# A change to a kernel

A Trainium2 kernel in Tile. Each change is traced through the code before it is run; then its result is given, and at the end why.

## The kernel

This version passes the check below. Parts that the changes do not touch are left out, as marked.

~~~python
from contextlib import ExitStack
import concourse.bass as bass
import concourse.tile as tile
from concourse import mybir
from concourse.masks import make_identity
# ... lines 6 to 11 stand in the diff
AF = mybir.ActivationFunctionType
ALU = mybir.AluOpType
AX = mybir.AxisListType
PSUM = bass.MemoryType.PSUM
P = 128
NEG = -1.0e30
BIG = 3.0e38
# ... lines 19 to 24 stand in the diff
    N, D = a["x"].shape
    (E,) = a["src"].shape
    NB = N // P
    KC = D // P
    HD = D // 2
    NCH = E // P
    R3, R4 = a["L1_gnn_W1"].shape[0], a["L2_gnn_W1"].shape[0]
    H0, H1 = a["L0_gnn_a_src1"].shape[0], a["L1_gnn_q1"].shape[1]
    assert N == 512 and D == 768 and E % P == 0 and H1 == 4
# ... lines 34 to 42 stand in the diff
    turn = [0]
    def evacuate(dst, src):
        turn[0] += 1
        if turn[0] % 2:
# ... lines 47 to 53 stand in the diff
            t = wpool.tile([P, KC // 2, D], F32, tag="w", name=f"{name}_{j}")
            nc.sync.dma_start(t, rows[:, j * (KC // 2) : (j + 1) * (KC // 2), :])
            blocks += [t[:, c, :] for c in range(KC // 2)]
        return blocks
    def row_on_all(pool, v, name, tag, bufs=None):
# ... lines 59 to 65 stand in the diff
            e = setup.tile([P, NCH], I32, tag=name, name=f"{name}_i")
            nc.scalar.dma_start(e, a[name].rearrange("(p c) -> p c", p=P))
            edges[name] = const.tile([P, NCH], F32, tag=name, name=f"{name}_f")
            nc.vector.tensor_copy(edges[name], e)
        nc.sync.dma_start(x, a["x"].rearrange("(b p) d -> p b d", p=P))
        nkeys = max(R3, R4) * N
        keys_i = setup.tile([P, nkeys], I32, tag="keys", name="keys_i")
# ... lines 73 to 75 left out
        ident = const.tile([P, P], F32, tag="ident", name="ident")
        make_identity(nc, ident)
        eps = const.tile([P, 1], F32, tag="eps", name="eps")
        nc.vector.memset(eps, LN_EPS)
        ones = const.tile([P, 1], F32, tag="ones", name="ones")
# ... lines 81 to 83 left out
        brow = setup.tile([nrows, P], F32, tag="brow", name="brow")
        first, at = {}, 0
# ... lines 86 to 94 left out
    def bias_column(name, c):
        return bcols[:, first[name] + c : first[name] + c + 1]
# ... lines 97 to 103 left out
    def count_edges(pool, key, r):
        banks = [bank(f"cnt_{key}_{r}_{b}") for b in range(NB)]
        for c in range(NCH):
            hot_d = pool.tile([P, N], F16, tag="hot_d", name=f"hot_d_{key}_{r}_{c}")
            nc.vector.tensor_scalar(
                hot_d, keys[:, :N], edges["dst"][:, c : c + 1], None, op0=ALU.is_equal
            )
            hot_s = pool.tile([P, N], F16, tag="hot_s", name=f"hot_s_{key}_{r}_{c}")
            nc.vector.tensor_scalar(
                hot_s, keys[:, r * N : (r + 1) * N], edges[key][:, c : c + 1], None,
                op0=ALU.is_equal,
            )
            for b in range(NB):
                nc.tensor.matmul(
                    banks[b], hot_d[:, b * P : (b + 1) * P], hot_s,
                    start=(c == 0), stop=(c == NCH - 1),
                )
        return banks
    def transpose_nodes(dst, rows, b, name):
        for j in range(2):
            pt = bank(f"{name}_t{b}_{j}")
            for i in range(KC // 2):
                c = j * (KC // 2) + i
                nc.tensor.transpose(
                    pt[:, i * P : (i + 1) * P], rows[:, c * P : (c + 1) * P], ident
                )
            evacuate(
                dst[:, j * (KC // 2) : (j + 1) * (KC // 2), b * P : (b + 1) * P],
                pt[:, :HD].rearrange("p (c n) -> p c n", n=P),
            )
    def project(xT, w, b, name):
        halves = []
        for j in range(2):
            ph = bank(f"{name}_{b}_{j}")
            for k in range(KC):
                nc.tensor.matmul(
                    ph[:, :HD], xT[:, k, b * P : (b + 1) * P], w[k][:, j * HD : (j + 1) * HD],
                    start=(k == 0), stop=(k == KC - 1),
# ... lines 142 to 148 stand in the diff
        up = tmp.tile([P, N], F32, tag="elu_r", name=f"{name}_r")
        nc.scalar.activation(up, ps, AF.Relu, bias=bias)
        nc.vector.scalar_tensor_tensor(dst, ex, -1.0, up, op0=ALU.add, op1=ALU.add)
    def softmax_weights(z, mask, cnt, name):
        nc.vector.scalar_tensor_tensor(z, z, SLOPE, z, op0=ALU.mult, op1=ALU.max)
        nmax = small.tile([P, 1], F32, tag="nmax", name=f"{name}_nmax")
        nc.vector.tensor_tensor_reduce(
            out=z, in0=z, in1=mask, scale=-1.0, scalar=BIG,
            op0=ALU.add, op1=ALU.min, accum_out=nmax,
        )
        nc.scalar.activation(z, z, AF.Exp, bias=nmax, scale=-1.0)
        den = small.tile([P, 1], F32, tag="den", name=f"{name}_den")
        nc.vector.tensor_tensor_reduce(
            out=z, in0=z, in1=cnt, scale=1.0, scalar=SOFT_EPS,
            op0=ALU.mult, op1=ALU.add, accum_out=den,
        )
        nc.vector.reciprocal(den, den)
        nc.vector.tensor_scalar_mul(z, z, den)
    def transpose_weights(dst, z, b, nk, name):
        for g in range(nk // NB):
            pt = bank(f"{name}_{b}_{g}")
            for i in range(NB):
                k = g * NB + i
                nc.tensor.transpose(pt[:, i * P : (i + 1) * P], z[:, k * P : (k + 1) * P], ident)
            evacuate(
# ... lines 174 to 202 stand in the diff
                po = bank(f"{name}_o{b}_{j}")
                sl = slice(j * HD, (j + 1) * HD)
                for k in range(nk):
                    nc.tensor.matmul(
# ... lines 207 to 217 stand in the diff
            dst, packed, DIGIT * k, (1 << DIGIT) - 1,
            op0=ALU.logical_shift_right, op1=ALU.bitwise_and,
        )
    with tc.tile_pool(name="pack", bufs=1) as pack, tc.tile_pool(name="hotp", bufs=4) as hot:
        pairs = {1: (9, 1), 2: (65, 1), 3: (513, 1), 4: (241, 17), 5: (331, 99)}
        t3, t4 = types["edge_type_3"], types["edge_type_4"]
        jj = pack.tile([P, NCH], F32, tag="jj", name="jj")
        low = pack.tile([P, NCH], F32, tag="low", name="low")
        term = pack.tile([P, NCH], F32, tag="term", name="term")
        fac = [pack.tile([P, NCH], F32, tag=f"fac{i}", name=f"fac{i}") for i in range(2)]
        nc.vector.scalar_tensor_tensor(jj, t4, 3.0, t3, op0=ALU.add, op1=ALU.subtract)
        nc.vector.tensor_scalar(term, t4, float(R4 - 1), None, op0=ALU.is_lt)
        nc.vector.tensor_tensor(jj, jj, term, op=ALU.mult)
        nc.vector.tensor_scalar(term, t3, 2.0, 56.0, op0=ALU.is_equal, op1=ALU.mult)
        nc.vector.tensor_scalar(low, t3, 1.0, 7.0, op0=ALU.is_ge, op1=ALU.mult)
# ... lines 233 to 243 left out
        banks = [bank(f"pk_{b}") for b in range(NB)]
        for c in range(NCH):
            cc = slice(c, c + 1)
            hot_d = hot.tile([P, N], F16, tag="hot_d", name=f"hot_d_{c}")
            nc.vector.tensor_scalar(
                hot_d, keys[:, :N], edges["dst"][:, cc], fac[0][:, cc],
                op0=ALU.is_equal, op1=ALU.mult,
            )
            hot_s = hot.tile([P, N], F16, tag="hot_s", name=f"hot_s_{c}")
            nc.vector.tensor_scalar(
                hot_s, keys[:, :N], edges["src"][:, cc], fac[1][:, cc],
                op0=ALU.is_equal, op1=ALU.mult,
            )
            for b in range(NB):
                nc.tensor.matmul(
                    banks[b], hot_d[:, b * P : (b + 1) * P], hot_s,
# ... lines 260 to 268 stand in the diff
        total = pack.tile([P, NB, N], F32, tag="total", name="total")
        nc.vector.tensor_add(total, d[0], d[1])
        nc.vector.tensor_add(total, total, d[2])
        seen = pack.tile([P, 2], F32, tag="seen", name="seen")
        flat = total.rearrange("p b n -> p (b n)")
        nc.vector.tensor_reduce(seen[:, 0:1], flat, axis=AX.X, op=ALU.add)
        nc.vector.tensor_reduce(seen[:, 1:2], flat, axis=AX.X, op=ALU.max)
        nc.vector.tensor_scalar(
            seen[:, 1:2], seen[:, 1:2], float((1 << DIGIT) - 1), MANY, op0=ALU.is_gt, op1=ALU.mult
        )
        nc.vector.tensor_add(seen[:, 0:1], seen[:, 0:1], seen[:, 1:2])
        pf = bank("pf")
# ... lines 281 to 286 stand in the diff
        xT = node.tile([P, KC, N], F32, tag="xT", name="xT_0")
        for b in range(NB):
            transpose_nodes(xT, x[:, b, :], b, "x0")
        if fits:
            with tc.tile_pool(name="dig3", bufs=2) as work:
                packed = work.tile([P, NB, N], I32, tag="packed", name="packed3", bufs=1)
                nc.sync.dma_start(packed, packed_store)
                for r in range(R3):
                    d = work.tile([P, NB, N], I32, tag="d", name=f"d3_{r}")
                    digit(d, packed, r)
                    nc.scalar.copy(c3[:, :, r, :], d)
        else:
            with tc.tile_pool(name="hot3", bufs=4) as hot:
                for r in range(R3):
# ... lines 301 to 307 left out
        with (
            tc.tile_pool(name="l0", bufs=1) as l0,
            tc.tile_pool(name="l0_h", bufs=7) as hpool,
            tc.tile_pool(name="l0_w", bufs=2) as work,
        ):
# ... lines 313 to 316 left out
            h2 = [l0.tile([P, D], F32, tag=f"h2_{b}", name=f"h2_{b}") for b in range(NB)]
# ... lines 318 to 329 left out
            def weights(cols, name):
# ... lines 331 to 336 left out
                for b in range(NB):
                    z = work.tile([P, N], F32, tag="z", name=f"{name}_z{b}", bufs=5)
                    nc.scalar.activation(z, pk, AF.Identity, bias=cols[:, 1, b : b + 1])
                    softmax_weights(z, mask[:, b, :], ctot[:, b, :], f"{name}_{b}")
                    zs.append(z)
                return zs
            def transposed(zs, name):
                wT = work.tile([P, NB, N], F32, tag="wT", name=f"{name}_wT")
                for b in range(NB):
                    transpose_weights(wT, zs[b], b, NB, f"{name}_wt")
                return wT
            class Head:
                def __init__(self, i):
                    self.i, self.name = i, f"g{i}"
# ... lines 351 to 357 stand in the diff
                    h = hpool.tile([P, D], F32, tag="h", name=f"{self.name}_h{b}")
                    for j, ph in enumerate(project(xT, self.w, b, f"{self.name}_p")):
                        evacuate(h[:, j * HD : (j + 1) * HD], ph[:, :HD])
                    self.h.append(h)
                    score_columns(self.cols, self.rows, h, b, self.name)
                def score(self):
                    self.z = weights(self.cols, self.name)
                def aggregate(self):
                    wT = transposed(self.z, self.name)
                    self.y = []
                    for c in range(KC):
                        po = bank(f"{self.name}_o{c}")
                        for k in range(NB):
                            nc.tensor.matmul(
                                po, self.h[k][:, c * P : (c + 1) * P], wT[:, k, :],
# ... lines 373 to 382 stand in the diff
                            ph = bank(f"{self.name}_s{b}_{j}")
                            for k in range(KC):
                                nc.tensor.matmul(
                                    ph[:, :HD], self.y[k][:, b * P : (b + 1) * P], w[k][:, sl],
                                    start=(k == 0), stop=(k == KC - 1),
                                )
                            if self.i == 0:
                                evacuate(h2[b][:, sl], ph[:, :HD])
                            else:
                                nc.vector.tensor_add(h2[b][:, sl], h2[b][:, sl], ph[:, :HD])
# ... lines 393 to 395 left out
            for i in range(H0):
# ... lines 397 to 403 left out
                head.aggregate()
                if after:
                    after.project(3)
                head.second()
                head = after
            rows2 = attention_rows(a["L0_gnn_a_src2"][0], a["L0_gnn_a_dst2"][0], "g_last")
            cols2 = small.tile([P, 2, NB], F32, tag="cols", name="g_last_cols")
            for b in range(NB):
                score_columns(cols2, rows2, h2[b], b, "g_last")
# ... lines 413 to 419 stand in the diff
        with (
            tc.tile_pool(name="l1", bufs=1) as l1,
            tc.tile_pool(name="l1_w", bufs=2) as work,
        ):
            xr = [l1.tile([P, NB, D], F32, tag=f"xr{r}", name=f"xr{r}") for r in range(R3)]
            def typed_nodes(xT, w, q, k, heads, name):
                qk = l1.tile([P, KC, 2 * heads], F32, tag=f"qk{heads}", name=f"{name}_qk")
                nc.gpsimd.dma_start(qk[:, :, :heads], q.rearrange("(c p) h -> p c h", p=P))
                nc.gpsimd.dma_start(qk[:, :, heads:], k.rearrange("(c p) h -> p c h", p=P))
                cols = l1.tile([P, R3, NB, 2 * heads], F32, tag=f"cols{heads}", name=f"{name}_cols")
                def columns(r, b):
                    rT = work.tile([P, KC, P], F32, tag="rT", name=f"{name}_rT{r}_{b}")
                    transpose_nodes(rT, xr[r][:, b, :], 0, f"{name}_{r}_{b}")
                    pc = bank(f"{name}_c{r}_{b}")
                    for c in range(KC):
                        nc.tensor.matmul(
                            pc[:, : 2 * heads], rT[:, c, :], qk[:, c, :],
                            start=(c == 0), stop=(c == KC - 1),
                        )
# ... lines 439 to 445 stand in the diff
                        if late:
                            columns(*late)
                        late = r, b
                columns(*late)
                return cols
            def weights(cols, heads, h, name):
                keys_on_all = work.tile([P, R3, N], F32, tag="kk", name=f"{name}_kk", bufs=1)
                for r in range(R3):
                    pk = bank(f"{name}_k{r}")
                    for b in range(NB):
                        nc.tensor.transpose(
                            pk[:, b * P : (b + 1) * P],
                            cols[:, r, b, heads + h : heads + h + 1].to_broadcast([P, P]), ident,
# ... lines 459 to 461 left out
                for b in range(NB):
                    z = work.tile([P, R3 * N], F32, tag="z", name=f"{name}_z{b}", bufs=3)
                    for r in range(R3):
                        nc.scalar.activation(
                            z[:, r * N : (r + 1) * N], keys_on_all[:, r, :], AF.Identity,
                            bias=cols[:, r, b, h : h + 1],
                        )
                    cnt = c3[:, b].rearrange("p r n -> p (r n)")
# ... lines 470 to 474 left out
            def transposed(zs, name):
                wT = work.tile([P, NK, N], F32, tag="wT", name=f"{name}_wT", bufs=1)
# ... lines 477 to 479 left out
            cols = typed_nodes(xT, a["L1_gnn_W1"], a["L1_gnn_q1"], a["L1_gnn_k1"], H1, "r1")
            xT = node.tile([P, KC, N], F32, tag="xT", name="xT_1b")
            open_banks = {}
            def aggregate(h, wT):
                lo, hi = h * (D // H1), (h + 1) * (D // H1)
                while lo < hi:
                    c, p0 = divmod(lo, P)
                    m = min(P - p0, hi - lo)
                    if c not in open_banks:
                        open_banks[c] = bank(f"r1_o{c}")
                    for k in range(NK):
                        r, b = divmod(k, NB)
                        nc.tensor.matmul(
                            open_banks[c][p0 : p0 + m, :], xr[r][:, b, lo : lo + m], wT[:, k, :],
# ... lines 494 to 500 stand in the diff
                zs = weights(cols, H1, h + 1, f"r1_{h + 1}") if h + 1 < H1 else None
                aggregate(h, wT)
                if zs:
# ... lines 504 to 515 stand in the diff
        all_types(adj)
        for b in range(NB):
            diag = adj[:, b, b * P : (b + 1) * P]
            nc.vector.tensor_add(diag, diag, ident)
        c3_stack.close()
        with ExitStack() as l2_stack:
            l2_m = l2_stack.enter_context(tc.tile_pool(name="l2_m", bufs=1))
            mT = l2_m.tile([P, R4, NB, N], F32, tag="mT", name="mT")
            with tc.tile_pool(name="cnt4", bufs=2) as work, tc.tile_pool(name="hot4", bufs=4) as hot:
                def mean_matrix(r, cnt):
                    deg = small.tile([P, NB], F32, tag="deg", name=f"deg{r}")
                    nc.vector.tensor_reduce(deg, cnt, axis=AX.X, op=ALU.add)
                    nc.vector.tensor_scalar_max(deg, deg, 1.0)
                    nc.vector.reciprocal(deg, deg)
                    for b in range(NB):
                        nc.vector.tensor_scalar_mul(cnt[:, b, :], cnt[:, b, :], deg[:, b : b + 1])
# ... lines 532 to 557 stand in the diff
                mean_matrix(*late)
            l2 = l2_stack.enter_context(tc.tile_pool(name="l2", bufs=1))
# ... lines 560 to 566 stand in the diff
                            evacuate(hr[:, b, j * HD : (j + 1) * HD], ph[:, :HD])
                    h.append(hr)
                return h
            NK4 = R4 * NB
            cur = xT
# ... lines 572 to 578 stand in the diff
                    cs = slice(c * P, (c + 1) * P)
                    for k in range(KC):
                        nc.tensor.matmul(po, root[k][:, cs], cur[:, k, :], start=(k == 0), stop=False)
                    for k in range(NK4):
                        r, b = divmod(k, NB)
                        nc.tensor.matmul(
                            po, h[r][:, b, cs], mT[:, r, b, :], start=False, stop=(k == NK4 - 1)
                        )
                    nc.scalar.activation(
                        new[:, c, :], po, AF.Relu, bias=bias_column(f"L2_gnn_b{i}", c)
# ... lines 589 to 602 stand in the diff
            nc.scalar.activation(dinv, dinv, AF.Sqrt)
            nc.vector.reciprocal(dinv, dinv)
            for b in range(NB):
# ... lines 606 to 612 stand in the diff
                        nc.vector.tensor_scalar_mul(
                            h[:, b, j * HD : (j + 1) * HD], ph[:, :HD], dinv[:, b : b + 1]
                        )
                return h
            h = scaled_nodes(xT, a["L3_gnn_W1"], "d1")
            for b in range(NB):
                transpose_weights(aT, adj[:, b, :], b, NB, "at")
            yT = l3.tile([P, KC, N], F32, tag="yT", name="d_yT")
            for c in range(KC):
                po = bank(f"d1_o{c}")
                for k in range(NB):
                    nc.tensor.matmul(
                        po, h[:, k, c * P : (c + 1) * P], aT[:, k, :],
                        start=(k == 0), stop=(k == NB - 1),
                    )
# ... lines 628 to 639 stand in the diff
    with cmp.Else():
        layers(False)
_INS = [
    "x", "src", "dst", "edge_type_3", "edge_type_4",
    "L0_gnn_W1", "L0_gnn_a_src1", "L0_gnn_a_dst1", "L0_gnn_b1",
    "L0_gnn_W2", "L0_gnn_a_src2", "L0_gnn_a_dst2", "L0_gnn_b2",
    "L1_gnn_W1", "L1_gnn_q1", "L1_gnn_k1", "L1_gnn_b1",
# ... lines 647 to 649 left out
    "L2_gnn_W3", "L2_gnn_root3", "L2_gnn_b3",
    "L3_gnn_W1", "L3_gnn_b1", "L3_gnn_W2", "L3_gnn_b2",
# ... lines 652 to 676 left out
~~~

## The check

Each version is built for the chip and then run in the instruction-level simulator with its race detector on. The run must end, and the outputs must be finite and agree with the reference within bounds. A version can fail by a data race, a semaphore race, a deadlock, NaN or inf, wrong values, a read of memory that it has not written, or a refusal by the build. The simulator fills memory that was never written with NaN and refuses most reads of bytes that still belong to an earlier tile. Tile gives a tile its slot at its first write; tiles of one tag take their slots in the order in which the code first writes them, while other ready work may be reordered; a deadlock over slots is found when the kernel is built.

## Change 1, to the kernel above

~~~diff
--- before.py
+++ after.py
@@ -6,6 +6,7 @@
 from concourse._compat import with_exitstack
 F32 = mybir.dt.float32
 F16 = mybir.dt.float16
+F32R = mybir.dt.float32r
 I32 = mybir.dt.int32
 DIGIT = 3
 MANY = 16384.0
@@ -19,6 +20,8 @@
 SOFT_EPS = 1e-16
 LN_EPS = 1e-5
 SLOPE = 0.2
+ROUND = 1.0 - 2.0**-13
+SPLIT = 4096.0
 @with_exitstack
 def gnn_stack_kernel(ctx: ExitStack, tc: tile.TileContext, a: dict, out: bass.AP):
     nc = tc.nc
@@ -34,9 +37,7 @@
     assert R3 == 3 and R4 == 4 and E < MANY
     const = ctx.enter_context(tc.tile_pool(name="const", bufs=1))
     small = ctx.enter_context(tc.tile_pool(name="small", bufs=4))
-    wpool = ctx.enter_context(tc.tile_pool(name="weights", bufs=4))
-    node = ctx.enter_context(tc.tile_pool(name="node", bufs=1))
-    tmp = ctx.enter_context(tc.tile_pool(name="tmp", bufs=2))
+    xpool = ctx.enter_context(tc.tile_pool(name="xpool", bufs=1))
     psum = ctx.enter_context(tc.tile_pool(name="psum", bufs=8, space=PSUM))
     def bank(name):
         return psum.tile([P, 512], F32, tag="bank", name=name)
@@ -47,7 +48,7 @@
             nc.scalar.copy(dst, src)
         else:
             nc.vector.tensor_copy(dst, src)
-    def load_weight(w, name):
+    def load_weight(w, name, wpool):
         rows = w.rearrange("(c p) f -> p c f", p=P)
         blocks = []
         for j in range(2):
@@ -59,7 +60,7 @@
         t = pool.tile([P, D], F32, tag=tag, name=name, bufs=bufs)
         nc.gpsimd.dma_start(t, bass.AP(tensor=v.tensor, offset=v.offset, ap=[[0, P], [1, D]]))
         return t
-    x = node.tile([P, NB, D], F32, tag="x", name="x")
+    x = xpool.tile([P, NB, D], F32, tag="x", name="x")
     edges = {}
     with tc.tile_pool(name="setup", bufs=1) as setup:
         for name in ("src", "dst", "edge_type_3", "edge_type_4"):
@@ -142,7 +143,7 @@
                 )
             halves.append(ph)
         return halves
-    def elu(dst, ps, bias, name):
+    def elu(tmp, dst, ps, bias, name):
         ex = tmp.tile([P, N], F32, tag="elu_e", name=f"{name}_e")
         nc.vector.tensor_scalar(ex, ps, bias, 0.0, op0=ALU.add, op1=ALU.min)
         nc.scalar.activation(ex, ex, AF.Exp)
@@ -174,29 +175,30 @@
                 dst[:, g * NB : (g + 1) * NB, b * P : (b + 1) * P],
                 pt.rearrange("p (k n) -> p k n", n=P),
             )
-    def residual_with_bias(bias):
+    def residual_with_bias(tmp, bias):
         brow = row_on_all(tmp, bias, "bias_row", "row", bufs=1)
         for b in range(NB):
             nc.gpsimd.tensor_tensor(x[:, b, :], x[:, b, :], brow, op=ALU.add)
-    def add_and_norm(halves, b, name):
+    def add_and_norm(tmp, halves, b, name):
         y = tmp.tile([P, D], F32, tag="y", name=f"{name}_y{b}")
+        norm(x[:, b, :], y, halves, x[:, b, :], b, name)
+    def norm(dst, y, halves, res, b, name):
         stats = small.tile([P, 2, 6], F32, tag="stats", name=f"{name}_stats{b}")
         for j in range(2):
             half = y[:, j * HD : (j + 1) * HD]
-            nc.vector.tensor_tensor(
-                half, halves[j][:, :HD], x[:, b, j * HD : (j + 1) * HD], op=ALU.add
-            )
+            if halves:
+                nc.vector.tensor_tensor(
+                    half, halves[j][:, :HD], res[:, j * HD : (j + 1) * HD], op=ALU.add
+                )
             nc.vector.bn_stats(stats[:, j, :], half)
         mv = small.tile([P, 2], F32, tag="mv", name=f"{name}_mv{b}")
         nc.vector.bn_aggr(mv, stats)
         rstd = small.tile([P, 1], F32, tag="rstd", name=f"{name}_rstd{b}")
         nc.scalar.activation(rstd, mv[:, 1:2], AF.Sqrt, bias=eps)
         nc.vector.reciprocal(rstd, rstd)
-        nc.vector.tensor_scalar(
-            x[:, b, :], y, mv[:, 0:1], rstd, op0=ALU.subtract, op1=ALU.mult
-        )
-    def row_layer_end(lhs, rhs, nk, bias, name, extra=None, nextT=None):
-        residual_with_bias(bias)
+        nc.vector.tensor_scalar(dst, y, mv[:, 0:1], rstd, op0=ALU.subtract, op1=ALU.mult)
+    def row_layer_end(tmp, lhs, rhs, nk, bias, name, nextT=None):
+        residual_with_bias(tmp, bias)
         for b in range(NB):
             halves = []
             for j in range(2):
@@ -207,11 +209,12 @@
                         po[:, :HD], lhs(k, b), rhs(k)[:, sl], start=(k == 0), stop=(k == nk - 1)
                     )
                 halves.append(po)
-            add_and_norm(halves, b, name)
+            add_and_norm(tmp, halves, b, name)
             if nextT is not None:
                 transpose_nodes(nextT, x[:, b, :], b, f"{name}_x")
     dram = ctx.enter_context(tc.tile_pool(name="dram", bufs=1, space=bass.MemoryType.DRAM))
     packed_store = dram.tile([P, NB, N], I32, tag="packed", name="packed_store")
+    packedT_store = dram.tile([P, NB, N], I32, tag="packedT", name="packedT_store")
     flag = const.tile([1, 1], I32, tag="flag", name="flag")
     def digit(dst, packed, k):
         nc.vector.tensor_scalar(
@@ -260,9 +263,20 @@
                     start=(c == 0), stop=(c == NCH - 1),
                 )
         packed = pack.tile([P, NB, N], I32, tag="packed", name="packed")
+        packed_f = pack.tile([P, NB, N], F32, tag="packed_f", name="packed_f")
         for b in range(NB):
-            evacuate(packed[:, b, :], banks[b])
+            nc.vector.tensor_copy(packed[:, b, :], banks[b])
+            nc.scalar.copy(packed_f[:, b, :], banks[b])
         nc.sync.dma_start(packed_store, packed)
+        packedT = pack.tile([P, NB, N], I32, tag="packedT", name="packedT")
+        for k in range(NB):
+            pt = bank(f"pkt_{k}")
+            for b in range(NB):
+                nc.tensor.transpose(
+                    pt[:, b * P : (b + 1) * P], packed_f[:, b, k * P : (k + 1) * P], ident
+                )
+            nc.scalar.copy(packedT[:, k, :], pt)
+        nc.sync.dma_start(packedT_store, packedT)
         d = [pack.tile([P, NB, N], I32, tag=f"d{r}", name=f"d{r}") for r in range(R3)]
         for r in range(R3):
             digit(d[r], packed, r)
@@ -281,6 +295,10 @@
         nc.tensor.matmul(pf[:1, :1], seen[:, 0:1], ones, start=True, stop=True)
         nc.vector.tensor_copy(flag, pf[:1, :1])
     def layers(fits):
+        arm = ExitStack()
+        wpool = arm.enter_context(tc.tile_pool(name="weights", bufs=4))
+        node = arm.enter_context(tc.tile_pool(name="node", bufs=1))
+        tmp = arm.enter_context(tc.tile_pool(name="tmp", bufs=2))
         c3_stack = ExitStack()
         c3_pool = c3_stack.enter_context(tc.tile_pool(name="counts3", bufs=1, side="right"))
         c3 = c3_pool.tile([P, NB, R3, N], F32, tag="c3", name="c3")
@@ -351,7 +369,7 @@
                     self.rows = attention_rows(
                         a["L0_gnn_a_src1"][i], a["L0_gnn_a_dst1"][i], self.name
                     )
-                    self.w = load_weight(a["L0_gnn_W1"][:, i * D : (i + 1) * D], f"{self.name}_w1")
+                    self.w = load_weight(a["L0_gnn_W1"][:, i * D : (i + 1) * D], f"{self.name}_w1", wpool)
                     self.cols = small.tile([P, 2, NB], F32, tag="cols", name=f"{self.name}_cols")
                     self.h = []
                 def project(self, b):
@@ -373,10 +391,10 @@
                                 start=(k == 0), stop=(k == NB - 1),
                             )
                         y = work.tile([P, N], F32, tag="y1", name=f"{self.name}_y{c}", bufs=7)
-                        elu(y, po, bias_column("L0_gnn_b1", self.i * KC + c), f"{self.name}_elu{c}")
+                        elu(tmp, y, po, bias_column("L0_gnn_b1", self.i * KC + c), f"{self.name}_elu{c}")
                         self.y.append(y)
                 def second(self):
-                    w = load_weight(a["L0_gnn_W2"][self.i * D : (self.i + 1) * D, :], f"{self.name}_w2")
+                    w = load_weight(a["L0_gnn_W2"][self.i * D : (self.i + 1) * D, :], f"{self.name}_w2", wpool)
                     for b in range(NB):
                         for j in range(2):
                             sl = slice(j * HD, (j + 1) * HD)
@@ -413,7 +431,7 @@
             wT2 = transposed(weights(cols2, "g_last"), "g_last")
             xT = node.tile([P, KC, N], F32, tag="xT", name="xT_1")
             row_layer_end(
-                lambda k, b: wT2[:, k, b * P : (b + 1) * P], lambda k: h2[k], NB,
+                tmp, lambda k, b: wT2[:, k, b * P : (b + 1) * P], lambda k: h2[k], NB,
                 a["L0_gnn_b2"], "l0", nextT=xT,
             )
         NK = R3 * NB
@@ -439,7 +457,7 @@
                     nc.vector.tensor_copy(cols[:, r, b, :], pc[:, : 2 * heads])
                 late = None
                 for r in range(R3):
-                    wr = load_weight(w[r], f"{name}_w{r}")
+                    wr = load_weight(w[r], f"{name}_w{r}", wpool)
                     for b in range(NB):
                         for j, ph in enumerate(project(xT, wr, b, f"{name}_p{r}")):
                             evacuate(xr[r][:, b, j * HD : (j + 1) * HD], ph[:, :HD])
@@ -494,7 +512,7 @@
                             start=(k == 0), stop=(k == NK - 1),
                         )
                     if p0 + m == P:
-                        elu(xT[:, c, :], open_banks.pop(c), bias_column("L1_gnn_b1", c), f"r1_elu{c}")
+                        elu(tmp, xT[:, c, :], open_banks.pop(c), bias_column("L1_gnn_b1", c), f"r1_elu{c}")
                     lo += m
             wT = transposed(weights(cols, H1, 0, "r1_0"), "r1_0")
             for h in range(H1):
@@ -504,12 +522,17 @@
                     wT = transposed(zs, f"r1_{h + 1}")
             cols = typed_nodes(xT, a["L1_gnn_W2"], a["L1_gnn_q2"], a["L1_gnn_k2"], 1, "r2")
             wT = transposed(weights(cols, 1, 0, "r2"), "r2")
-            xT = node.tile([P, KC, N], F32, tag="xT", name="xT_2")
+            xT = None if fits else node.tile([P, KC, N], F32, tag="xT", name="xT_2")
             row_layer_end(
-                lambda k, b: wT[:, k, b * P : (b + 1) * P],
+                tmp, lambda k, b: wT[:, k, b * P : (b + 1) * P],
                 lambda k: xr[k // NB][:, k % NB, :], NK,
                 a["L1_gnn_b2"], "l1", nextT=xT,
             )
+        if fits:
+            c3_stack.close()
+            arm.close()
+            split_layers()
+            return
         adj_stack = ExitStack()
         adj_pool = adj_stack.enter_context(tc.tile_pool(name="adj", bufs=1))
         adj = adj_pool.tile([P, NB, N], F32, tag="adj", name="adj")
@@ -532,26 +555,11 @@
                     for b in range(NB):
                         transpose_weights(mT[:, r], cnt[:, b, :], b, NB, f"mt{r}")
                 late = None
-                if fits:
-                    rest = work.tile([P, NB, N], F32, tag="rest", name="rest", bufs=1)
-                    packed = work.tile([P, NB, N], I32, tag="packed", name="packed4", bufs=1)
-                    nc.sync.dma_start(packed, packed_store)
                 for r in range(R4):
                     cnt = work.tile([P, NB, N], F32, tag="cnt", name=f"cnt4_{r}")
-                    if not fits:
-                        banks = count_edges(hot, "edge_type_4", r)
-                        for b in range(NB):
-                            nc.scalar.copy(cnt[:, b, :], banks[b])
-                    elif r < R4 - 1:
-                        d = work.tile([P, NB, N], I32, tag="d", name=f"d4_{r}")
-                        digit(d, packed, R3 + r)
-                        nc.scalar.copy(cnt, d)
-                        nc.vector.tensor_sub(rest, rest if r else adj, cnt)
-                    else:
-                        cnt = rest
-                        for b in range(NB):
-                            diag = rest[:, b, b * P : (b + 1) * P]
-                            nc.vector.tensor_sub(diag, diag, ident)
+                    banks = count_edges(hot, "edge_type_4", r)
+                    for b in range(NB):
+                        nc.scalar.copy(cnt[:, b, :], banks[b])
                     if late:
                         mean_matrix(*late)
                     late = r, cnt
@@ -560,7 +568,7 @@
             def typed_nodes(xT, w, name):
                 h = []
                 for r in range(R4):
-                    wr = load_weight(w[r], f"{name}_w{r}")
+                    wr = load_weight(w[r], f"{name}_w{r}", wpool)
                     hr = l2.tile([P, NB, D], F32, tag=f"h{r}", name=f"{name}_h{r}")
                     for b in range(NB):
                         for j, ph in enumerate(project(xT, wr, b, f"{name}_p{r}")):
@@ -572,7 +580,7 @@
             for i in (1, 2):
                 name = f"c{i}"
                 h = typed_nodes(cur, a[f"L2_gnn_W{i}"], name)
-                root = load_weight(a[f"L2_gnn_root{i}"], f"{name}_root")
+                root = load_weight(a[f"L2_gnn_root{i}"], f"{name}_root", wpool)
                 new = l2.tile([P, KC, N], F32, tag=f"yT{i}", name=f"yT{i}")
                 for c in range(KC):
                     po = bank(f"{name}_o{c}")
@@ -589,14 +597,14 @@
                     )
                 cur = new
             h = typed_nodes(cur, a["L2_gnn_W3"], "c3")
-            root = load_weight(a["L2_gnn_root3"], "c3_root")
+            root = load_weight(a["L2_gnn_root3"], "c3_root", wpool)
             xT = node.tile([P, KC, N], F32, tag="xT", name="xT_3")
             def left(k, b):
                 bs = slice(b * P, (b + 1) * P)
                 return cur[:, k, bs] if k < KC else mT[:, (k - KC) // NB, (k - KC) % NB, bs]
             def right(k):
                 return root[k] if k < KC else h[(k - KC) // NB][:, (k - KC) % NB, :]
-            row_layer_end(left, right, KC + NK4, a["L2_gnn_b3"], "l2", nextT=xT)
+            row_layer_end(tmp, left, right, KC + NK4, a["L2_gnn_b3"], "l2", nextT=xT)
         with tc.tile_pool(name="l3", bufs=1) as l3:
             dinv = l3.tile([P, NB], F32, tag="dinv", name="dinv")
             nc.vector.tensor_reduce(dinv, adj, axis=AX.X, op=ALU.add)
@@ -606,7 +614,7 @@
                 nc.vector.tensor_scalar_mul(adj[:, b, :], adj[:, b, :], dinv[:, b : b + 1])
             aT = l3.tile([P, NB, N], F32, tag="aT", name="aT")
             def scaled_nodes(xT, w, name):
-                w = load_weight(w, f"{name}_w")
+                w = load_weight(w, f"{name}_w", wpool)
                 h = l3.tile([P, NB, D], F32, tag=f"{name}_h", name=f"{name}_h")
                 for b in range(NB):
                     for j, ph in enumerate(project(xT, w, b, f"{name}_p")):
@@ -628,12 +636,279 @@
                 nc.scalar.activation(yT[:, c, :], po, AF.Relu, bias=bias_column("L3_gnn_b1", c))
             h = scaled_nodes(yT, a["L3_gnn_W2"], "d2")
             row_layer_end(
-                lambda k, b: aT[:, k, b * P : (b + 1) * P], lambda k: h[:, k, :], NB,
+                tmp, lambda k, b: aT[:, k, b * P : (b + 1) * P], lambda k: h[:, k, :], NB,
                 a["L3_gnn_b2"], "l3",
             )
             for b in range(NB):
                 nc.sync.dma_start(out[b * P : (b + 1) * P, :], x[:, b, :])
         adj_stack.close()
+        arm.close()
+    cT_store = dram.tile([R4 + 1, P, NB, N], F32, tag="cT", name="cT_store")
+    def split_layers():
+        ctx2 = ExitStack()
+        split = ctx2.enter_context(tc.tile_pool(name="split", bufs=1))
+        halves2 = ctx2.enter_context(tc.tile_pool(name="halves", bufs=2))
+        raws = ctx2.enter_context(tc.tile_pool(name="raw", bufs=3))
+        weights = []
+        for i in (1, 2, 3):
+            rels = a[f"L2_gnn_W{i}"]
+            weights += [a[f"L2_gnn_root{i}"]] + [rels[r] for r in range(R4)]
+        weights += [a["L3_gnn_W1"], a["L3_gnn_W2"]]
+        units = [
+            w.rearrange("(c p) f -> p c f", p=P)[:, :, j * HD : (j + 1) * HD]
+            for w in weights for j in range(2)
+        ]
+        PIECES, AHEAD = 3, 2
+        KP = KC // PIECES
+        raw, forms, done = {}, {}, [0, 0]
+        def load_raw():
+            at = done[0]
+            if at < PIECES * len(units):
+                u, p = divmod(at, PIECES)
+                raw[at] = raws.tile([P, KP, HD], F32, tag="raw", name=f"raw{u}_{p}")
+                nc.sync.dma_start(raw[at], units[u][:, p * KP : (p + 1) * KP, :])
+                done[0] += 1
+        def split_piece():
+            at = done[1]
+            if at >= PIECES * len(units):
+                return
+            while done[0] <= min(at + AHEAD, PIECES * len(units) - 1):
+                load_raw()
+            u, p = divmod(at, PIECES)
+            if p == 0:
+                forms[u] = [
+                    halves2.tile([P, KC, HD], F32R, tag=f"w{f}", name=f"w{f}_{u}") for f in range(3)
+                ]
+            hm, lo, df = (t[:, p * KP : (p + 1) * KP, :] for t in forms[u])
+            w = raw.pop(at)
+            nc.scalar.mul(hm, w, ROUND / SPLIT)
+            nc.vector.scalar_tensor_tensor(lo, hm, -SPLIT, w, op0=ALU.mult, op1=ALU.add)
+            nc.vector.tensor_sub(df, hm, lo)
+            done[1] += 1
+        S = [split.tile([P, KC, N], F32R, tag=f"s{f}", name=f"s{f}") for f in range(3)]
+        def split_nodes(rows, b, name, relu=False):
+            for j in range(2):
+                pt = bank(f"{name}_t{b}_{j}")
+                for i in range(KC // 2):
+                    c = j * (KC // 2) + i
+                    nc.tensor.transpose(
+                        pt[:, i * P : (i + 1) * P], rows[:, c * P : (c + 1) * P], ident
+                    )
+                v = pt[:, :HD].rearrange("p (c n) -> p c n", n=P)
+                hi, lo, df = (
+                    t[:, j * (KC // 2) : (j + 1) * (KC // 2), b * P : (b + 1) * P] for t in S
+                )
+                nc.scalar.activation(hi, v, AF.Relu if relu else AF.Copy, scale=ROUND)
+                if relu:
+                    nc.vector.scalar_tensor_tensor(lo, v, 0.0, hi, op0=ALU.max, op1=ALU.subtract)
+                else:
+                    nc.vector.tensor_sub(lo, v, hi)
+                nc.vector.scalar_tensor_tensor(df, lo, SPLIT, hi, op0=ALU.mult, op1=ALU.subtract)
+        open_group = []
+        def close_group():
+            if open_group:
+                open_group.pop()()
+        unit = [0]
+        def product(evac, name, between=()):
+            u = unit[0]
+            unit[0] += 1
+            while done[1] < PIECES * (u + 1):
+                split_piece()
+            hm, lo, df = forms.pop(u)
+            for b in range(NB):
+                bs = slice(b * P, (b + 1) * P)
+                po = bank(f"{name}_{b}")
+                for k in range(KC):
+                    nc.tensor.matmul(
+                        po[:, :HD], S[0][:, k, bs], hm[:, k, :], start=(k == 0), stop=False
+                    )
+                    nc.tensor.matmul(
+                        po[:, :HD], S[1][:, k, bs], lo[:, k, :], start=False, stop=(k == KC - 1)
+                    )
+                nc.scalar.mul(po[:, :HD], po[:, :HD], SPLIT + 1.0)
+                close_group()
+                def rest(b=b, bs=bs, po=po):
+                    for k in range(KC):
+                        nc.tensor.matmul(
+                            po[:, :HD], S[2][:, k, bs], df[:, k, :],
+                            start=False, stop=(k == KC - 1), skip_group_check=True,
+                        )
+                    evac(b, po)
+                open_group.append(rest)
+                if b < len(between):
+                    between[b]()
+                if b < PIECES:
+                    split_piece()
+        def new_h(name):
+            hi = halves2.tile([P, NB, HD + 2], F32R, tag="h_hi", name=f"{name}_hi")
+            lo = halves2.tile([P, NB, HD], F32R, tag="h_lo", name=f"{name}_lo")
+            return hi, lo
+        def split_h(h, b, po, scale=None):
+            hi, lo = (t[:, b, :HD] for t in h)
+            if scale is None:
+                nc.scalar.copy(hi, po[:, :HD])
+                nc.vector.tensor_sub(lo, po[:, :HD], hi)
+            else:
+                nc.scalar.activation(hi, po[:, :HD], AF.Copy, scale=scale)
+                nc.vector.scalar_tensor_tensor(
+                    lo, po[:, :HD], scale, hi, op0=ALU.mult, op1=ALU.subtract
+                )
+        def aggregate(cT, h, b, name, ones=0):
+            po = bank(f"{name}_{b}")
+            bs = slice(b * P, (b + 1) * P)
+            for k in range(NB):
+                nc.tensor.matmul(
+                    po[:, : HD + ones], cT[:, k, bs], h[0][:, k, : HD + ones],
+                    start=(k == 0), stop=False,
+                )
+                nc.tensor.matmul(
+                    po[:, :HD], cT[:, k, bs], h[1][:, k, :], start=False, stop=(k == NB - 1)
+                )
+            return po
+        packedT = split.tile([P, NB, N], I32, tag="packedT", name="packedT_b")
+        nc.sync.dma_start(packedT, packedT_store)
+        def new_c(name):
+            return halves2.tile([P, NB, N], F32R, tag="cT", name=name)
+        def int_tile(name):
+            return halves2.tile([P, N], I32, tag=name, name=name)
+        def decode(cT, r, k):
+            v = packedT[:, k, :]
+            if r < R4 - 1:
+                d = int_tile("dig")
+                digit(d, v, R3 + r)
+                nc.scalar.copy(cT[:, k, :], d)
+            else:
+                sums = []
+                for i, (op, by) in enumerate(
+                    ((ALU.bitwise_and, 511), (ALU.logical_shift_right, 3 * DIGIT))
+                ):
+                    d = int_tile(f"dig{i}")
+                    nc.vector.tensor_scalar(d, v, by, None, op0=op)
+                    nc.vector.tensor_scalar(d, d, 73.0, None, op0=ALU.mult)
+                    digit(d, d, 2)
+                    sums.append(d)
+                nc.vector.tensor_sub(cT[:, k, :], sums[0], sums[1])
+                t = halves2.tile([P, N], F32R, tag="tot", name=f"tot{k}")
+                nc.scalar.copy(t, sums[0])
+                diag = t[:, k * P : (k + 1) * P]
+                nc.vector.tensor_add(diag, diag, ident)
+                nc.sync.dma_start(cT_store[R4, :, k, :], t.bitcast(F32))
+            if k == NB - 1:
+                nc.sync.dma_start(cT_store[r], cT.bitcast(F32))
+        acc = split.tile([P, NB, D], F32, tag="acc", name="acc")
+        deg = split.tile([P, R4, NB], F32, tag="deg", name="deg")
+        rdeg = split.tile([P, R4, NB], F32, tag="rdeg", name="rdeg")
+        dinv = split.tile([P, NB], F32, tag="dinv", name="dinv")
+        def bias_row(v, name):
+            return row_on_all(split, v, name, "brow")
+        def last_two(first, second, end):
+            first(0)
+            for b in range(NB):
+                if b + 1 < NB:
+                    first(b + 1)
+                second(b)
+                if b:
+                    end(b - 1)
+            return lambda: end(NB - 1)
+        for b in range(NB):
+            split_piece() if b < PIECES else None
+            split_nodes(x[:, b, :], b, "x2")
+        late_end = None
+        for i in (1, 2, 3):
+            name = f"c{i}"
+            brow = bias_row(a[f"L2_gnn_b{i}"], f"{name}_b")
+            cTs = {}
+            if i == 3:
+                for b in range(NB):
+                    nc.gpsimd.tensor_tensor(x[:, b, :], x[:, b, :], brow, op=ALU.add)
+            def fetch(r):
+                cTs[r] = new_c(f"{name}_cT{r}")
+                if i > 1:
+                    nc.gpsimd.dma_start(cTs[r], cT_store[r])
+            for j in range(2):
+                js = slice(j * HD, (j + 1) * HD)
+                def keep(b, po, js=js, brow=brow):
+                    other = x[:, b, js] if i == 3 else brow[:, js]
+                    nc.vector.tensor_add(acc[:, b, js], po[:, :HD], other)
+                product(keep, f"{name}_root{j}", [late_end] if late_end else ())
+                late_end = None
+            hs = {}
+            def agg(r, j, b):
+                js = slice(j * HD, (j + 1) * HD)
+                count = i == 1 and j == 0
+                po = aggregate(cTs[r], hs[r, j], b, f"{name}_a{r}_{j}", 2 if count else 0)
+                col = rdeg[:, r, b : b + 1]
+                if count:
+                    nc.vector.tensor_copy(deg[:, r, b : b + 1], po[:, HD : HD + 1])
+                    nc.vector.tensor_scalar_max(col, po[:, HD : HD + 1], 1.0)
+                    nc.vector.reciprocal(col, col)
+                nc.vector.scalar_tensor_tensor(
+                    acc[:, b, js], po[:, :HD], col, acc[:, b, js], op0=ALU.mult, op1=ALU.add
+                )
+            order = [(r, j) for r in range(R4) for j in range(2)]
+            for at, (r, j) in enumerate(order):
+                h = hs[r, j] = new_h(f"{name}_h{r}_{j}")
+                if i == 1 and j == 0:
+                    nc.vector.tensor_copy(h[0][:, :, HD:], ones.to_broadcast([P, NB, 2]))
+                jobs = ()
+                if j == 0 and r < 2 or j == 1 and 1 <= r < R4 - 1:
+                    to = r if j == 0 else r + 1
+                    fetch(to)
+                    if i == 1:
+                        jobs = [lambda to=to, k=k: decode(cTs[to], to, k) for k in range(NB)]
+                product(lambda b, po, h=h: split_h(h, b, po), f"{name}_p{r}_{j}", jobs)
+                if 0 < at < len(order) - 1:
+                    close_group()
+                    for b in range(NB):
+                        agg(*order[at - 1], b)
+            close_group()
+            def end(b, i=i, name=name):
+                if i < 3:
+                    split_nodes(acc[:, b, :], b, name, relu=True)
+                else:
+                    norm(x[:, b, :], acc[:, b, :], None, None, b, "l2")
+                    split_nodes(x[:, b, :], b, "x3")
+            late_end = last_two(
+                lambda b: agg(R4 - 1, 0, b), lambda b: agg(R4 - 1, 1, b), end
+            )
+        nc.vector.tensor_reduce(dinv, deg.rearrange("p r b -> p b r"), axis=AX.X, op=ALU.add)
+        nc.vector.tensor_scalar_add(dinv, dinv, 1.0)
+        nc.scalar.activation(dinv, dinv, AF.Sqrt)
+        nc.vector.reciprocal(dinv, dinv)
+        cT = new_c("d_cT")
+        nc.gpsimd.dma_start(cT, cT_store[R4])
+        for i in (1, 2):
+            name = f"d{i}"
+            brow = bias_row(a[f"L3_gnn_b{i}"], f"{name}_b")
+            if i == 2:
+                for b in range(NB):
+                    nc.gpsimd.tensor_tensor(x[:, b, :], x[:, b, :], brow, op=ALU.add)
+            hs = {}
+            def agg(j, b):
+                js = slice(j * HD, (j + 1) * HD)
+                po = aggregate(cT, hs[j], b, f"{name}_a{j}")
+                other = x[:, b, js] if i == 2 else brow[:, js]
+                nc.vector.scalar_tensor_tensor(
+                    acc[:, b, js], po[:, :HD], dinv[:, b : b + 1], other, op0=ALU.mult, op1=ALU.add
+                )
+            for j in range(2):
+                h = hs[j] = new_h(f"{name}_h{j}")
+                product(
+                    lambda b, po, h=h: split_h(h, b, po, dinv[:, b : b + 1]), f"{name}_p{j}",
+                    [late_end] if late_end else (),
+                )
+                late_end = None
+            close_group()
+            def end(b, i=i, name=name):
+                if i == 1:
+                    split_nodes(acc[:, b, :], b, name, relu=True)
+                else:
+                    y = split.tile([P, D], F32, tag="y", name=f"out_{b}", bufs=2)
+                    norm(y, acc[:, b, :], None, None, b, "l3")
+                    nc.sync.dma_start(out[b * P : (b + 1) * P, :], y)
+            late_end = last_two(lambda b: agg(0, b), lambda b: agg(1, b), end)
+        late_end()
+        ctx2.close()
     ok = nc.values_load(flag, min_val=0, max_val=1 << 24)
     with tc.If(ok == E) as cmp:
         layers(True)
~~~

### Trace

1. Diff in order.
 - Constants: `F32R`, `ROUND`, `SPLIT`.
 - Pools: `wpool`, `node` and `tmp` move into `layers` under `arm`; `x` moves to `xpool`. Signatures gain `wpool` or `tmp`.
 - `norm` is split out of `add_and_norm`.
 - Setup adds `packed_f`, `packedT`, four `pkt_{k}` banks and `packedT_store`.
 - `layers(True)` ends after L1, closes `c3_stack` and `arm`, and calls `split_layers`. The `fits` branch of the L2 counts goes.
 - `split_layers`: pools `split`, `halves` (2), `raw` (3); PSUM tag "bank" (8); DRAM `cT_store`.

2. Names. Does a printed use of `wpool`, `tmp` or `node` survive outside `layers`? `load_weight`, `elu`, `residual_with_bias`, `add_and_norm` and `row_layer_end` all take them as arguments, and every printed call passes them. Lines 97 to 103 are left out, so a use there cannot be checked.

3. Setup transpose. `banks[b]` holds [dst in block b, src]. `pt[:, b*P:(b+1)*P]` receives `packed_f[:, b, k*P:...]` transposed, so `packedT[:, k, :]` is [src in block k, all dst]. As stationary operand, `cT[:, k, bs]` contracts over src and gives dst block b, which is the wanted product. Both readers of `banks[b]` are separate engines on one bank; Tile serialises such pairs. At most four count banks plus four `pkt` banks are live, with eight slots.

4. Decode. Digits 0 to 2 are the type-3 digits, 3 to 5 the first three type-4 ones. For the last relation, `v & 511` is d0+8·d1+64·d2. Times 73 = 1+8+64, its octal digit 2 is d0+d1+d2, with no carry while the total is at most 7. The flag guarantees that: a total above 7 adds `MANY`, so `ok == E` fails. 511·73 = 37303, exact in the fp32 ALU. `sums[0] - sums[1]` is the count of type 3, and `sums[0]` plus `ident` is the adjacency. Counts are small integers, so rounding them to F32R loses nothing.

5. The split arithmetic. Let x = hi+xl and w = 4096·hm+wl. The first phase sums hi·hm + xl·wl, scaled by 4097. The second adds (4096·xl − hi)(hm − wl) = 4096·xl·hm − 4096·xl·wl − hi·hm + hi·wl. The total is 4096·hi·hm + xl·wl + 4096·xl·hm + hi·wl = x·w. Correct.
 Does the PSUM accumulation survive `nc.scalar.mul(po[:, :HD], po[:, :HD], SPLIT + 1.0)`? The Trainium skill's PSUM page states that ScalarE writes neither set nor clear the written-bits, and that a matmul without the first flag accumulates onto engine-written data where the bit is set. The k=0 matmul set those columns, and nothing else starts in that bank before `rest`. The group restart carries `skip_group_check=True`.

6. Weight pieces. 34 units: ten per L2 layer times three, plus four. The products run root0, root1, then (r, j), then d1 and d2 by j: the order of `weights`.
 Trip 0: three `split_piece` calls beside `split_nodes` finish unit 0. Product u makes unit u+1's pieces at b=0,1,2.
 `raw`: at piece `at`, loads reach `at+2`; the slot for `at+2` was piece `at-1`, consumed already. Three slots suffice.
 `w{f}`, two slots: unit u+1 takes unit u-1's slot. The last reader of u-1 is its `rest(3)`, issued at the latest by `close_group()` at b=0 of product u, before `split_piece()` at b=0. Could the slot wait form a cycle? No: the reader precedes the writer in code. The last unit returns at `at >= PIECES * len(units)`.

7. `h` and `cT` slots. At at=0, h(0,0); at=1, h(0,1), closed, then agg(0,0); at=2, h(1,0) in slot 0, whose readers are issued. at=6 runs agg(2,1); at=7, h(3,1) takes its slot; `last_two` runs (3,0) and (3,1).
 `cT`: fetch 0 at at=0, 1 at at=2, 2 at at=3, 3 at at=5. cT2 takes cT0's slot after agg(0,1) at at=2; cT3 takes cT1's after agg(1,1) at at=4. The next layer's cT0 and cT1 follow agg(2,1) and agg(3,1). Each first read comes later: agg(2,0) is at at=5.

8. `late_end`. It runs in the next product after b=0's first phase and writes only slice 3 of `S`, first read by that product at b=3. It reads `acc[:, 3, :]`; `keep` overwrites that later. Late-bound `i`: `keep` and `agg` only run inside their own iteration, since the last root group closes in the (0,0) product; `end` binds `i=i`.
 For i=3, `x` is biased first, `keep` adds it, and `norm` then overwrites `x`. For d2 the bias comes after d1's product has run `late_end`. Order holds.

9. Unwritten bytes? `h_hi` has HD+2 columns; the last two are read only when `count`, that is i=1 and j=0, exactly where `ones.to_broadcast` writes them. Product writes columns up to HD for all b. `deg` and `rdeg` are filled for all r, b at i=1, j=0. `cT_store[0..3]` is written at k=3 of each decode, row R4 at each k; later reads are Tile-tracked.
 In `aggregate` the stop flag falls on a matmul covering only HD columns, while columns 384 and 385 are written by 386-wide ones. On the chip the stop flag has no effect, per the PSUM page; whether a check minds is not shown.

10. Legality. The F32 to F32R loads of `cT` go through `nc.gpsimd`, and the DMA page makes an F32R destination a cast, allowed only there. Stores use `bitcast(F32)` on sync, so no cast. Matmul operands are F32R on both sides, written as F32R by ACT, DVE or a casting DMA. DVE instructions take at most one PSUM input: `tensor_sub(lo, v, hi)` and `tensor_add(acc, po, other)` comply. Widths 384 and 386 fit one bank.
 Open form questions are `ones.to_broadcast([P, NB, 2])` from [P, 1] and a per-partition scale on `AF.Copy`; nothing printed forbids either.

11. Space in bytes per partition. `halves`: w 55296, h_hi 12352, h_lo 12288, cT 16384, dig tags 12288, tot 4096 = 112704. `split`: S 36864, packedT 8192, acc 12288, brow 3072, y 6144, small about 160 = 66720. `raw` 9216. `x` 12288. Sum 200928 of about 212,800, leaving about 11,900 for `const` and `small`. `keys` costs 4096 or 8192 by dtype (lines left out), `ident` 512, the printed edge tiles 4·NCH·4. The sum cannot be closed, though ordinary sizes fit.

12. PSUM slots in the new arm. At most two open `po` plus one or two transposes or aggregates; every bank's reader is issued within a few tiles. No cycle over eight slots.

13. Weighing. No ordering, slot or value fault was found. The riskiest access is the accumulation after the in-place scale in PSUM, closed by the set written-bits and `start=False`. Remaining risks are a refusal (space, the broadcast, the group form) ahead of a numeric one. The forecast is a pass.

Verdict before the run: it passes the check (chance of passing: 72 in 100).

### Result

The version passed the check. It also gave the right result on a Trainium2 chip.

## Why change 1 passed

A near version read memory that it had not written, or went out of bounds:

~~~text
RuntimeError: Attempt to read data for sbuf tensor acc_5459 (id: 795) accessed memory that's potentially conflicting with
  - r1_elu4_e_4672 (line 147, id: 732)
  - l1_y3_5427 (line 183, id: 787)
~~~

From that version to this one:

~~~diff
--- before.py
+++ after.py
@@ -828,5 +828,5 @@
             for j in range(2):
                 js = slice(j * HD, (j + 1) * HD)
-                def keep(b, po):
+                def keep(b, po, js=js, brow=brow):
                     other = x[:, b, js] if i == 3 else brow[:, js]
                     nc.vector.tensor_add(acc[:, b, js], po[:, :HD], other)
@@ -863,5 +863,5 @@
                         agg(*order[at - 1], b)
             close_group()
-            def end(b):
+            def end(b, i=i, name=name):
                 if i < 3:
                     split_nodes(acc[:, b, :], b, name, relu=True)
@@ -900,5 +900,5 @@
                 late_end = None
             close_group()
-            def end(b):
+            def end(b, i=i, name=name):
                 if i == 1:
                     split_nodes(acc[:, b, :], b, name, relu=True)
~~~

The easiest place to break is a write delayed past its loop. `product` defers each block's second phase in `open_group`. Block 3 of root half 0 is therefore evacuated only by the first `close_group()` inside `product` for j=1, and by then the loop has already set `js` to columns 384 to 767. `def keep(b, po, js=js, brow=brow):` fixes the slice when `keep` is made, so `acc[:, 3, 0:384]` gets its root term.

In the near version `def keep(b, po):` looked `js` up when called. Half 0 of block 3 went into columns 384 to 767, half 1 later overwrote it, and columns 0 to 383 stayed unwritten in layer 1. The first accumulation there, `acc[:, b, js]` in `agg(0, 0, 3)`, is likely the refused read; the message names only the tile. It fits: `acc` takes space freed by `arm.close()`, and `r1_elu4_e` and `l1_y3` are tiles of `tmp`. `brow` is set once per layer, before `keep` is made, and each `keep` is called within its layer, so binding it changes nothing. The two `end` hunks mend another fault, which this message does not report: `late_end` calls `end(NB - 1)` in the next turn of the loop, where an unbound `i` would choose the wrong branch for block 3 of c2, c3 and d1.

The rule, that a Python closure reads a loop variable when called, is Python's own; the simulator's refusal of an earlier tile's bytes comes from the message.

The trace in hindsight. The forecast was right. Step 8 came nearest: it saw that a deferred `keep` needs its loop variables, but tested only `i` ("only run inside their own iteration"). That holds for `i`; the call does leave its iteration of `j`, and `js=js` closes that. The trace never tested it, and step 13 put the main risk in the PSUM rescaling instead.

Recounted and correct: 34 units, 37303, 200928 bytes, the fetches at 0, 2, 3 and 5, and the split identity. The result settles the open space sum in step 11 and the forms left open in steps 9 and 10. Steps 2 and 11 rested partly on left-out lines.

To carry over. When a change defers a callback past the loop turn that made it, list every loop variable the callback reads, inner ones included, and check that each is bound when the callback is made or unchanged when it is called.
